# A change to a kernel

A Trainium2 kernel in raw Bass for eight cores. Each change is traced through the code before it is run; then its result is given, and at the end why.

## The inputs

From the reference program:

~~~python
kernel_name = 'mk_recurrent_d1_jaxref_2048_70be0d'
~~~

The reference program's inputs, by name, type and shape, before any split over the cores:

~~~text
L0_attn_x: float32 [4, 4096, 2048]
L0_attn_wq_down: float32 [1536, 2048]
L0_attn_wq_up: float32 [2048, 1536]
L0_attn_wq_rope: float32 [1024, 1536]
L0_attn_q_norm_w: float32 [1536]
L0_attn_wkv_down: float32 [512, 2048]
L0_attn_kv_norm_w: float32 [512]
L0_attn_wkv_up: float32 [4096, 512]
L0_attn_wk_rope: float32 [64, 2048]
L0_attn_wo: float32 [2048, 2048]
L0_ffn_gate_w: float32 [5632, 2048]
L0_ffn_up_w: float32 [5632, 2048]
L0_ffn_down_w: float32 [2048, 5632]
L0_ffn_gate_s: float32 [5632]
L0_ffn_up_s: float32 [5632]
L0_ffn_down_s: float32 [2048]
~~~

## The kernel

This version passes the check below. Parts that the changes do not touch are left out, as marked.

~~~python
import math
import numpy as np
import ml_dtypes
from contextlib import ExitStack
import concourse.bass as bass
import concourse.mybir as mybir
from concourse.bass_utils import run_bass_kernel_spmd
F32 = mybir.dt.float32
BF16 = mybir.dt.bfloat16
AF = mybir.ActivationFunctionType
ALU = mybir.AluOpType
AX = mybir.AxisListType
BF = ml_dtypes.bfloat16
B_, S, D = 4, 4096, 2048
NH, DN, DR, DV = 16, 128, 64, 128
QR, KVR, INTER = 1536, 512, 5632
NDC = D // 128
# ... lines 18 to 23 stand in the diff
THETA = 10000.0
OWN = S // 2
NB = OWN // 128
VS = 132
def _own_rows(par):
    return np.concatenate([np.arange(128) + (2 * i + par) * 128 for i in range(NB)])
# ... lines 30 to 33 left out
def _tiles(mat, rows, cols):
# ... lines 35 to 38 left out
def _prep(inputs):
# ... lines 40 to 68 left out
    for c in range(8):
        b, par = c // 2, c % 2
        own, oth = _own_rows(par), _own_rows(1 - par)
        rows = np.concatenate([own, oth])
# ... lines 73 to 85 left out
class Gate:
    def __init__(self, e):
        self.e = e
        self.passed = {}
    def wait_ge(self, sem, n):
        if n > self.passed.get(sem.name, 0):
            self.e.wait_ge(sem, n)
            self.passed[sem.name] = n
class Tally:
    def __init__(self, sem, step=1):
        self.sem, self.step, self.n = sem, step, 0
    def up(self, ins):
        ins.then_inc(self.sem, self.step)
        self.n += self.step
        return self.n
def rank(keys):
    return {k: i + 1 for i, k in enumerate(keys)}
def r3(ap2d, nchunks):
    return ap2d.rearrange("p (a f) -> p a f", a=nchunks)
LAG = 4
NP, NPT = 4, 6
# ... lines 107 to 112 stand in the diff
    ein = "ExternalInput"
    xk_d = dt("xk", [S, D], F32, ein)
    csk_d = dt("csk", [128, S], F32, ein)
    csq_d = dt("csq", [256, OWN], F32, ein)
    mask_d = dt("mask", [128, 256], BF16, ein)
    wqd_d = dt("wqd", [128, NDC * QR], F32, ein)
# ... lines 119 to 121 left out
    wup_d = dt("wup", [NH * 128, 20 * 128], F32, ein)
    wo_d = dt("woP", [4 * 128, NH * 512], F32, ein)
    gate_d = dt("gateP", [NIC * 128, D], F32, ein)
    up_d = dt("upP", [NIC * 128, D], F32, ein)
    down_d = dt("downP", [4 * 128, NIC * 512], F32, ein)
    qnw_d = dt("qnw", [128, NRQ], F32, ein)
    kvnw_d = dt("kvnw", [128, NRKV], F32, ein)
    gs_d = dt("gs", [128, NIC], F32, ein)
    us_d = dt("us", [128, NIC], F32, ein)
    ds_d = dt("ds", [128, D], F32, ein)
    i16_d = dt("ident16", [128, 128], BF16, ein)
    i32_d = dt("ident32", [128, 128], F32, ein)
    out_d = dt("out", [OWN, D], F32, "ExternalOutput")
    xnscr = dt("xnscr", [4 * 128, NDC * 512], BF16, "Internal")
    kvscr = dt("kvscr", [8 * 128, NRKV * 512], BF16, "Internal")
    qpscr = dt("qpscr", [8 * 128, OWN], BF16, "Internal")
    oscr = dt("oscr", [4 * 128, NH * 512], BF16, "Internal")
# ... lines 139 to 145 stand in the diff
        sems = lambda n, k: [sem(f"{n}{i}") for i in range(k)]
        i16 = sbt("i16", [128, 128], BF16)
        i32 = sbt("i32", [128, 128], F32)
# ... lines 149 to 157 stand in the diff
            sb = lambda n, sh, d: ctx.enter_context(nc.sbuf_tensor(n, sh, d))
            ps = lambda n, sh, d: ctx.enter_context(nc.psum_tensor(n, sh, d))
            wqd = sb("wqd_s", [128, NDC * QR], BF16)
            wkvd = sb("wkvd_s", [128, NDC * KVR], BF16)
            wkr = sb("wkr_s", [128, NDC * 128], BF16)
            qnw = sb("qnw_s", [128, NRQ], F32)
            kvnw = sb("kvnw_s", [128, NRKV], F32)
            xb = [sb(f"xb{i}", [128, D], F32) for i in range(2)]
            xn = [sb(f"xn{i}", [128, D], BF16) for i in range(2)]
            xt = [sb(f"xt{i}", [128, NDC * 512], BF16) for i in range(2)]
            st6 = [sb(f"st6_{i}", [128, 24], F32) for i in range(2)]
            mv = [sb(f"mv{i}", [128, 2], F32) for i in range(2)]
            ln = [sb(f"ln{i}", [128, 6], F32) for i in range(2)]
# ... lines 171 to 183 left out
            consts_in, kvw_in, qw_in = sem("a_consts_in"), sem("a_kvw_in"), sem("a_qw_in")
            x_in, xt_in, cs_in = sems("a_x_in", 2), sems("a_xt_in", 8), sems("a_cs_in", 2)
            xn_out, kv_out = sems("a_xn_out", 2), sem("a_kv_out")
            job_done, sum_done, bc_done = sem("a_job_done"), sem("a_sum_done"), sem("a_bc_done")
            ln_root, xn_done, sq_done = sem("a_ln_root"), sem("a_xn_done"), sem("a_sq_done")
            n_root, rb_done = sem("a_n_root"), sem("a_rb_done")
            add_done = sem("a_add_done")
            ones_set, var_inv, ln_set, freed = sem("a_ones_set"), sem("a_var_inv"), sem("a_ln_set"), sem("a_freed")
            kro_set, n_inv, u_read = sem("a_kro_set"), sem("a_n_inv"), sem("a_u_read")
# ... lines 193 to 491 left out
        sbc = lambda n, sh, d: cctx.enter_context(nc.sbuf_tensor(n, sh, d))
        kk, vv, qn, qp = [None] * 2, [None] * 2, [None] * 2, [None] * 2
        gw, uw = [None] * 2, [None] * 2
# ... lines 495 to 502 left out
        pads_set, hd_in, gu_in = sem("pads_set"), sems("hd_in", 2), sems("gu_in", 2)
        with ExitStack() as ctx:
            sb = lambda n, sh, d: ctx.enter_context(nc.sbuf_tensor(n, sh, d))
# ... lines 506 to 517 left out
            csq_in, wqr_in, qp_out = sem("r_csq_in"), sems("r_wqr_in", 4), sems("r_qp_out", 2)
            kv_in, wup_in, st_out = sems("r_kv_in", 8), sems("r_wup_in", 2), sems("r_st_out", 10)
            rot_mm, rot_set, rot_out = sem("r_rot_mm"), sem("r_rot_set"), sem("r_rot_out")
            piece_mm, act_copy, dve_copy, ones_v = sem("r_piece_mm"), sem("r_act_copy"), sem("r_dve_copy"), sem("r_ones_v")
# ... lines 522 to 527 left out
            def landing(m):
# ... lines 529 to 532 left out
                return r3(stv[k - 6][:], 8)[:, :, 0:128], r3(src[:], 8)
            def load_head(e, h):
                rows = slice(h * 128, (h + 1) * 128)
                i = h % 2
                e.dma_start(out=qn[i][:], in_=qscr[rows, :]).then_inc(hd_in[i], 16)
                for z in range(2):
                    row = ((h // 4) * 2 + z) * 128 + 32 * (h % 4)
                    e.dma_start(out=qp[i][z * 32:(z + 1) * 32, :], in_=qpscr[row:row + 32, :]).then_inc(hd_in[i], 16)
# ... lines 541 to 548 stand in the diff
                e.wait_ge(stage_done, ENGINES)
                for c in range(8):
                    e.dma_start(out=r3(kvcn[:], NRKV)[:, :, c * 512:(c + 1) * 512],
                                in_=r3(kvscr[c * 128:(c + 1) * 128, :], NRKV)).then_inc(kv_in[c], 16)
                for h in range(NH):
                    for k, (kind, c) in enumerate(PIECES):
                        copied(g, h * NPC + k)
                        rows = slice(h * 128, (h + 1) * 128)
                        if kind == "q":
                            dst, src = qscr[rows, c * 512:(c + 2) * 512], stg[k]
                        elif kind == "k":
                            dst, src = kscr[rows, c * 512:(c + 2) * 512], stg[k]
                        else:
                            dst, src = vscr[rows, c * 4 * VS:(c + 2) * 4 * VS], stv[k - 6]
                        e.dma_start(out=dst, in_=src[:]).then_inc(st_out[k], 16)
                        if k == 5:
                            for z in range(2):
                                row = ((h // 4) * 2 + z) * 128
# ... lines 567 to 569 left out
                for k in range(NPC):
                    g.wait_ge(st_out[k], 16 * NH)
                for z in range(2):
                    g.wait_ge(qp_out[z], 16 * NH)
# ... lines 574 to 608 left out
            def r_tensor(e):
                g = Gate(e)
                e.wait_ge(stage_done, ENGINES)
                for h in range(NH):
# ... lines 613 to 623 left out
                    for k, (kind, cc) in enumerate(PIECES):
                        m = h * NPC + k
                        copied(g, m - 3)
                        for z in range(2):
# ... lines 628 to 631 left out
                            if kind == "q":
                                for r in range(NRQ):
                                    mm = e.matmul(bk, W[:, (8 + r) * 128:(9 + r) * 128],
                                                  qraw[:, r * OWN + c * 512:r * OWN + (c + 1) * 512],
                                                  start=(r == 0), stop=(r == NRQ - 1))
                            elif kind == "k":
                                for r in range(NRKV):
                                    mm = e.matmul(bk, W[:, r * 128:(r + 1) * 128],
                                                  kvcn[:, r * S + c * 512:r * S + (c + 1) * 512],
                                                  start=(r == 0), stop=(r == NRKV - 1))
                            else:
                                for u in range(4):
                                    for r in range(NRKV):
                                        k0 = r * S + (c * 4 + u) * 128
                                        mm = e.matmul(bk[:, u * 128:(u + 1) * 128], kvcn[:, k0:k0 + 128],
# ... lines 647 to 653 left out
            def r_vec(e):
# ... lines 655 to 660 left out
                for h in range(NH):
# ... lines 662 to 666 left out
                    e.tensor_tensor(rp[0][:], E[:], cc, ALU.mult).then_inc(rot_set, 1)
                    e.tensor_tensor(rp[3][:], E[:], ss, ALU.mult).then_inc(rot_set, 1)
                    g.wait_ge(rot_mm, 2 * h + 2)
                    e.tensor_tensor(rp[1][:], O[:], ss, ALU.mult).then_inc(rot_set, 1)
                    e.tensor_tensor(rp[2][:], O[:], cc, ALU.mult).then_inc(rot_set, 1)
                    for k in range(1, NPC, 2):
                        m = h * NPC + k
                        dst, src = landing(m)
                        g.wait_ge(st_out[k], 16 * h)
                        g.wait_ge(piece_mm, m + 1)
                        e.tensor_copy(dst, src).then_inc(dve_copy, 1)
                g.wait_ge(rot_set, 4 * NH)
                g.wait_ge(dve_copy, NPC * NH // 2)
                e.nop().then_inc(stage_done, 1)
            @blk.scalar
            def r_scalar(e):
# ... lines 683 to 687 left out
                for h in range(NH):
                    for k in range(0, NPC, 2):
                        m = h * NPC + k
                        dst, src = landing(m)
                        g.wait_ge(st_out[k], 16 * h)
                        g.wait_ge(piece_mm, m + 1)
                        e.activation(dst, src, AF.Copy).then_inc(act_copy, 1)
                g.wait_ge(act_copy, NPC * NH // 2)
                g.wait_ge(csq_in, 32)
# ... lines 697 to 709 stand in the diff
            ps = lambda n, sh, d: ctx.enter_context(nc.psum_tensor(n, sh, d))
            pp = [sbc(f"pp{i}", [128, 1024], BF16) for i in range(NP)]
            pt = [sbc(f"pt{i}", [128, 1024], BF16) for i in range(NPT)]
            ost = [sbc(f"ost{i}", [128, OWN], BF16) for i in range(2)]
            ot = [sbc(f"ot{i}", [128, OWN], BF16) for i in range(2)]
            oacc = [sbc(f"oacc{i}", [128, VS], F32) for i in range(4)]
            nmx = [sbc(f"nmx{i}", [128, 1], F32) for i in range(8)]
            bia = [sbc(f"bia{i}", [128, 1], F32) for i in range(8)]
            fac = [sbc(f"fac{i}", [128, 1], F32) for i in range(8)]
            linv = [sbc(f"linv{i}", [128, 1], F32) for i in range(4)]
# ... lines 720 to 726 stand in the diff
            gu = sbc("gu", [128, NIC], F32)
            ps_s = [ps(f"ps_s{i}", [128, 1024], F32) for i in range(2)]
            ps_o = [ps(f"ps_o{i}", [128, 512], F32) for i in range(2)]
# ... lines 730 to 736 stand in the diff
            gu_mm, th_set, tg_set, h_set, gc_set = sem("b_gu_mm"), sem("b_th_set"), sem("b_tg_set"), sem("b_h_set"), sem("b_gc_set")
            UNITS = []
            for h in range(NH):
                for oi, i in enumerate(BORDER):
                    ns = i // 4 + 1
# ... lines 742 to 744 left out
            PER_H = NU // NH
            LASTU = {h: (h + 1) * PER_H - 1 for h in range(NH)}
            NGU = NIC * 4
            def width(i, s_, ns):
                return 512 if s_ < ns - 1 else 128 * (i % 4 + 1)
            def product_time(n):
                _, i, s_, ns, _ = UNITS[n]
# ... lines 752 to 790 left out
            def b_sync(e):
                g = Gate(e)
                e.wait_ge(stage_done, 2 * ENGINES)
                for ev_ in EVC:
                    if ev_[0] == "S":
                        n = ev_[1]
                        h, i, s_, ns, _ = UNITS[n]
# ... lines 798 to 802 left out
                    elif ev_[0] == "store" and ev_[1] < NH - 1 or ev_ == ("ot", NH - 1):
                        h = ev_[1]
                        g.wait_ge(o_set, (h + 1) * NB)
                        g.wait_ge(o_out[h % 2], 16 * (h // 2))
                        e.dma_start_transpose(out=r3(ot[h % 2][:], NB), in_=ost[h % 2][:]).then_inc(ot_in[h % 2], 16)
                for i in range(2):
                    g.wait_ge(ot_in[i], 16 * (NH // 2))
                e.nop().then_inc(stage_done, 1)
            @blk.gpsimd
            def b_gp(e):
                g = Gate(e)
                e.wait_ge(stage_done, 2 * ENGINES)
                load_gu(e, 1)
                e.memset(qp[1][64:128, :], 0.0).then_inc(pads_set, 1)
                g.wait_ge(pads_set, 2)
                def store_o(h):
# ... lines 819 to 824 stand in the diff
                        h, i = row // NB, BORDER[row % NB]
                        if row % NB == 0:
                            g.wait_ge(ot_in[h % 2], 16 * (h // 2))
                        g.wait_ge(inv_set, row + 1)
                        g.wait_ge(o_set, row)
                        e.tensor_scalar(ost[h % 2][:, i * 128:(i + 1) * 128], oacc[row % 4][:, 0:128],
                                        linv[row % 4][:], None, ALU.mult, ALU.bypass).then_inc(o_set, 1)
                    elif ev_[0] == "load":
                        h = ev_[1]
                        if h >= 2:
                            g.wait_ge(pv_done, LASTU[h - 2] + 1)
                        load_head(e, h)
                    elif ev_[0] == "store" and ev_[1] >= 1:
                        store_o(ev_[1] - 1)
                    elif ev_[0] == "U":
# ... lines 840 to 860 stand in the diff
                g = Gate(e)
                e.wait_ge(stage_done, 2 * ENGINES)
                for ev_ in EVC:
                    if ev_[0] == "S":
                        n = ev_[1]
                        h, i, s_, ns, _ = UNITS[n]
# ... lines 867 to 872 left out
                        P = r3(ps_s[n % 2][:], 2)
                        diag = s_ == ns - 1
                        qs = slice(i * 128, (i + 1) * 128)
                        ks = [slice(z * OWN + s_ * 512, z * OWN + s_ * 512 + w) for z in range(2)]
# ... lines 877 to 879 left out
                        for z in range(2):
                            mm = e.matmul(P[:, z, 0:w], qp[h % 2][:, qs], kro[:, ks[z]],
                                          start=False, stop=not diag, skip_group_check=True)
                        if diag:
                            for z in range(2):
                                mm = e.matmul(P[:, z, w - 128:w], i16[:], mask[:, z * 128:(z + 1) * 128],
                                              start=False, stop=True, skip_group_check=True)
                        mm.then_inc(sc_done, 1)
                    elif ev_[0] == "PV":
                        n = ev_[1]
                        h, i, s_, ns, _ = UNITS[n]
# ... lines 891 to 895 left out
                        for j in range(2 * nt):
                            kt = (j // nt) * NB + s_ * 4 + j % nt
                            mm = e.matmul(ps_o[n % 2][:, 0:129], pt[n % NPT][:, j * 128:(j + 1) * 128],
                                          V[:, kt, 0:129], start=(j == 0), stop=(j == 2 * nt - 1))
                        mm.then_inc(pv_done, 1)
                    elif ev_[0] in ("G", "U"):
                        u = ev_[1]
                        i, hf = u // 4, u % 4
                        if ev_[0] == "G":
# ... lines 905 to 907 left out
                            bk, W = ps_g, gw[i % 2]
                        else:
                            g.wait_ge(h_set, u)
                            bk, W = ps_u, uw[i % 2]
                        for dc in range(NDC):
                            mm = e.matmul(bk[:], W[:, dc * 128:(dc + 1) * 128], xc[hf][:, dc * 512:(dc + 1) * 512],
# ... lines 914 to 919 left out
            def b_vec(e):
# ... lines 921 to 923 left out
                e.tensor_scalar(gh[:], gs[:], 0.5, None, ALU.mult, ALU.bypass).then_inc(gc_set, 1)
                g.wait_ge(gc_set, 1)
                e.tensor_tensor(gu[:], gh[:], us[:], ALU.mult).then_inc(gc_set, 1)
                g.wait_ge(gc_set, 2)
                for ev_ in EVC:
                    if ev_[0] == "S":
                        n = ev_[1]
                        h, i, s_, ns, _ = UNITS[n]
# ... lines 932 to 934 left out
                        e.tensor_reduce(nmx[n % 8][:], r3(ps_s[n % 2][:], 2)[:, :, 0:w], AX.XY, ALU.max,
                                        negate=True)._wait_ge(sc_done, n + 1).then_inc(max_set, 1)
# ... lines 937 to 942 left out
                        b._wait_ge(max_set, n + 1).then_inc(bia_set, 1)
                    elif ev_[0] == "merge":
                        n = ev_[1]
                        h, i, s_, ns, row = UNITS[n]
                        A = oacc[row % 4]
                        O = ps_o[n % 2]
                        if s_ == 0:
                            g.wait_ge(o_set, row - 3)
                            e.tensor_copy(A[:, 0:129], O[:, 0:129])._wait_ge(pv_done, n + 1).then_inc(merged, 1)
                        else:
                            g.wait_ge(act_done, FAC[n])
                            g.wait_ge(merged, n)
                            e.scalar_tensor_tensor(A[:, 0:129], A[:, 0:129], fac[n % 8][:], O[:, 0:129],
                                                   ALU.mult, ALU.add)._wait_ge(pv_done, n + 1).then_inc(merged, 1)
                        if s_ == ns - 1:
# ... lines 958 to 971 stand in the diff
                g.wait_ge(h_set, NGU)
                e.nop().then_inc(stage_done, 1)
            @blk.scalar
            def b_scalar(e):
                g = Gate(e)
                e.wait_ge(stage_done, 2 * ENGINES)
                for out_, in_ in ((gs, gs_d), (us, us_d)):
                    e.dma_start(out=out_[:], in_=in_).then_inc(gs_in, 16)
# ... lines 980 to 982 left out
                for ev_ in EVC:
                    if ev_[0] == "S":
                        n = ev_[1]
                        h, i, s_, ns, _ = UNITS[n]
# ... lines 987 to 989 left out
                        e.activation(r3(pp[n % NP][:, 0:2 * w], 2), r3(ps_s[n % 2][:], 2)[:, :, 0:w], AF.Exp,
                                     bias=bia[n % 8][:], scale=scq[:, i:i + 1])._wait_ge(
                                         bia_set, n + 1).then_inc(act_done, 1)
                        if s_ > 0:
                            g.wait_ge(merged, n - 7)
                            e.activation(fac[n % 8][:], bia[(n - 1) % 8][:], AF.Exp, bias=bia[n % 8][:],
                                         scale=-1.0).then_inc(act_done, 1)
# ... lines 997 to 1003 stand in the diff
                for c in range(4):
# ... lines 1005 to 1140 stand in the diff
    maps, metas = _prep(inputs)
    if "nc" not in _BUILD_CACHE:
        _BUILD_CACHE["nc"] = build()
    nc = _BUILD_CACHE["nc"]
    res = run_bass_kernel_spmd(nc, maps, core_ids=list(range(8)))
    y = np.empty((B_, S, D), dtype=np.float32)
# ... lines 1147 to 1149 left out
~~~

## The check

Each version is built for the chip and then run in the instruction-level simulator with its race detector on. The run must end, and the outputs must be finite and agree with the reference within bounds. A version can fail by a data race, a semaphore race, a deadlock, NaN or inf, wrong values, a read of memory that it has not written, or a refusal by the build. The simulator fills memory that was never written with NaN and refuses most reads of bytes that still belong to an earlier tile.

## Change 1, to the kernel above

~~~diff
--- before.py
+++ after.py
@@ -18,6 +18,7 @@
 NRQ = QR // 128
 NRKV = KVR // 128
 NIC = INTER // 128
+NHC = NIC // 2
 SCALE = 1.0 / math.sqrt(DN + DR)
 EPS_LN, EPS_RMS = 1e-5, 1e-6
 NEG = -1.0e30
@@ -107,6 +108,8 @@
 BORDER = [15, 0, 14, 1, 13, 2, 12, 3, 11, 4, 10, 5, 9, 6, 8, 7]
 CSEQ = [0, 4, 1, 5, 2, 6, 3, 7]
 ENGINES = 5
+IORD = [i + z * NHC for i in range(NHC) for z in range(2)]
+A11, A12, A22, S1, S2, S3, S4 = range(7)
 def build():
     nc = bass.Bass("TRN2", target_bir_lowering=False)
     dt = lambda name, shape, dtype, kind: nc.dram_tensor(name, shape, dtype, kind=kind).ap()
@@ -139,7 +142,7 @@
     qscr = dt("qscr", [NH * 128, OWN], BF16, "Internal")
     kscr = dt("kscr", [NH * 128, S], BF16, "Internal")
     vscr = dt("vscr", [NH * 128, 32 * VS], BF16, "Internal")
-    hscr = dt("hscr", [2 * 128, NIC * 1024], BF16, "Internal")
+    hscr = dt("hscr", [7 * 128, NHC * 1024], BF16, "Internal")
     with ExitStack() as gctx:
         sbt = lambda n, sh, d: gctx.enter_context(nc.sbuf_tensor(n, sh, d))
         sem = lambda n: gctx.enter_context(nc.semaphore(n))
@@ -149,9 +152,10 @@
         ones = sbt("ones", [128, 128], F32)
         mask = sbt("mask_s", [128, 256], BF16)
         scq = sbt("scq", [128, NB], F32)
-        kro = sbt("kro", [128, S], BF16)
         stage_done = sem("stage_done")
         blk = gctx.enter_context(nc.Block())
+        kctx = gctx.enter_context(ExitStack())
+        kro = kctx.enter_context(nc.sbuf_tensor("kro", [128, S], BF16))
         rctx = gctx.enter_context(ExitStack())
         qraw = rctx.enter_context(nc.sbuf_tensor("qraw", [128, NRQ * OWN], BF16, side="right"))
         with ExitStack() as ctx:
@@ -541,8 +545,9 @@
                 e.dma_start(out=kk[i][:], in_=kscr[rows, :]).then_inc(hd_in[i], 16)
                 e.dma_start(out=vv[i][:], in_=vscr[rows, :]).then_inc(hd_in[i], 16)
             def load_gu(e, i):
-                e.dma_start(out=gw[i % 2][:], in_=gate_d[i * 128:(i + 1) * 128, :]).then_inc(gu_in[i % 2], 16)
-                e.dma_start(out=uw[i % 2][:], in_=up_d[i * 128:(i + 1) * 128, :]).then_inc(gu_in[i % 2], 16)
+                r0 = IORD[i] * 128
+                e.dma_start(out=gw[i % 2][:], in_=gate_d[r0:r0 + 128, :]).then_inc(gu_in[i % 2], 16)
+                e.dma_start(out=uw[i % 2][:], in_=up_d[r0:r0 + 128, :]).then_inc(gu_in[i % 2], 16)
             @blk.sync
             def r_sync(e):
                 g = Gate(e)
@@ -697,13 +702,15 @@
                 e.nop().then_inc(stage_done, 1)
         rctx.close()
         dctx = gctx.enter_context(ExitStack())
-        dw = [dctx.enter_context(nc.sbuf_tensor(f"dw{i}", [128, 4 * 512], BF16, side="right")) for i in range(4)]
-        dw_in = sems("d_dw_in", 4)
-        def load_dw(e, q):
-            blk_, pc = q // 11, q % 11
-            db = blk_ % 4
-            e.dma_start(out=dw[q % 4][:], in_=down_d[db * 128:(db + 1) * 128, pc * 2048:(pc + 1) * 2048]).then_inc(
-                dw_in[q % 4], 16)
+        PIECE = [(0, 4), (4, 10), (10, 16), (16, 22)]
+        NPI = len(PIECE)
+        PIECE_OF = {ic: k for k, (a, b) in enumerate(PIECE) for ic in range(a, b)}
+        b11 = [dctx.enter_context(nc.sbuf_tensor(f"b11_{k}", [128, (PIECE[k][1] - PIECE[k][0]) * 512], BF16, side="right"))
+               for k in range(2)]
+        b11_in = sems("d_b11_in", NPI)
+        def load_piece(e, tile, sem_, db, half, k):
+            a, b = (half * NHC + ic for ic in PIECE[k])
+            e.dma_start(out=tile[k][:], in_=down_d[db * 128:(db + 1) * 128, a * 512:b * 512]).then_inc(sem_, 16)
         with ExitStack() as ctx:
             head_tiles(1)
             sb = lambda n, sh, d: ctx.enter_context(nc.sbuf_tensor(n, sh, d))
@@ -720,7 +727,8 @@
             xc = [sbc(f"xc{i}", [128, NDC * 512], BF16) for i in range(4)]
             th = [sbc(f"th{i}", [128, 512], F32) for i in range(2)]
             tg = sbc("tg", [128, 512], F32)
-            hst = [sbc(f"hst{i}", [128, 1024], BF16) for i in range(3)]
+            hst = [sbc(f"hst{i}", [128, 1024], BF16) for i in range(4)]
+            hs2, hs3 = sbc("hs2", [128, 1024], BF16), sbc("hs3", [128, 1024], BF16)
             gs = sbc("gs_s", [128, NIC], F32)
             us = sbc("us_s", [128, NIC], F32)
             gh = sbc("gh", [128, NIC], F32)
@@ -730,7 +738,7 @@
             ps_g = ps("ps_g", [128, 512], F32)
             ps_u = ps("ps_u", [128, 512], F32)
             p_in, xc_in, gs_in = sems("b_p_in", NPT), sems("b_xc_in", 4), sem("b_gs_in")
-            ot_in, o_out, h_out = sems("b_ot_in", 2), sems("b_o_out", 2), sems("b_h_out", 3)
+            ot_in, o_out, h_out, hs_set = sems("b_ot_in", 2), sems("b_o_out", 2), sems("b_h_out", 7), sem("b_hs_set")
             sc_done, pv_done, act_done = sem("b_sc_done"), sem("b_pv_done"), sem("b_act_done")
             max_set, bia_set, merged, inv_set = sem("b_max_set"), sem("b_bia_set"), sem("b_merged"), sem("b_inv_set")
             o_set = sem("b_o_set")
@@ -819,6 +827,30 @@
                     g.wait_ge(ot_in[h % 2], 16 * (h // 2 + 1))
                     dst = oscr.rearrange("(g p) (h f) -> p g h f", p=128, h=NH)
                     e.dma_start(out=dst[:, :, h, :], in_=r3(ot[h % 2][:], 4)).then_inc(o_out[h % 2], 16)
+                def put_h(j, quad, tile):
+                    e.dma_start(out=hscr[j * 128:(j + 1) * 128, quad * 1024:(quad + 1) * 1024],
+                                in_=tile[:]).then_inc(h_out[j], 16)
+                def store_h(quad, k):
+                    if k != 1:
+                        put_h((A11, None, A12, A22)[k], quad, hst[k])
+                def store_sums(quad):
+                    n = 4 * quad
+                    a11, a21, a12, a22 = hst
+                    g.wait_ge(h_out[S3], 16 * quad)
+                    e.tensor_tensor(hs3[:], a11[:], a21[:], ALU.subtract).then_inc(hs_set, 1)
+                    g.wait_ge(hs_set, n + 1)
+                    put_h(S3, quad, hs3)
+                    e.tensor_tensor(a21[:], a21[:], a22[:], ALU.add).then_inc(hs_set, 1)
+                    g.wait_ge(hs_set, n + 2)
+                    put_h(S1, quad, a21)
+                    g.wait_ge(h_out[S2], 16 * quad)
+                    e.tensor_tensor(hs2[:], a21[:], a11[:], ALU.subtract).then_inc(hs_set, 1)
+                    g.wait_ge(hs_set, n + 3)
+                    put_h(S2, quad, hs2)
+                    g.wait_ge(h_out[A11], 16 * (quad + 1))
+                    e.tensor_tensor(a11[:], a12[:], hs2[:], ALU.subtract).then_inc(hs_set, 1)
+                    g.wait_ge(hs_set, n + 4)
+                    put_h(S4, quad, a11)
                 for ev_ in EVC:
                     if ev_[0] == "norm":
                         row = ev_[1]
@@ -840,21 +872,21 @@
                         u = ev_[1]
                         i, hf = u // 4, u % 4
                         if hf % 2 == 1:
-                            t = u // 2
                             g.wait_ge(h_set, u + 1)
-                            e.dma_start(out=hscr[(hf // 2) * 128:(hf // 2 + 1) * 128, i * 1024:(i + 1) * 1024],
-                                        in_=hst[t % 3][:]).then_inc(h_out[t % 3], 16)
+                            store_h(u // 8, u // 2 % 4)
+                        if hf == 3 and i % 2 == 1:
+                            store_sums(u // 8)
                         if hf == 3 and i + 2 < NIC:
                             load_gu(e, i + 2)
-                        if hf == 3 and i >= NIC - 4:
-                            load_dw(e, i - (NIC - 4))
+                        if hf == 3 and i >= NIC - 2:
+                            load_piece(e, b11, b11_in[i - (NIC - 2)], 0, 0, i - (NIC - 2))
                 if NH % 2 == 0:
                     store_o(NH - 2)
                 store_o(NH - 1)
                 for i in range(2):
                     g.wait_ge(o_out[i], 16 * (NH // 2))
-                for t in range(3):
-                    g.wait_ge(h_out[t], 16 * len(range(t, NGU // 2, 3)))
+                for j in range(7):
+                    g.wait_ge(h_out[j], 16 * NHC)
                 e.nop().then_inc(stage_done, 1)
             @blk.tensor
             def b_tensor(e):
@@ -958,14 +990,15 @@
                             e.reciprocal(linv[row % 4][:], A[:, 128:129])._wait_ge(merged, n + 1).then_inc(inv_set, 1)
                     elif ev_[0] == "U":
                         u = ev_[1]
-                        i, t = u // 4, u // 2
+                        i, quad, k = IORD[u // 4], u // 8, u // 2 % 4
                         g.wait_ge(th_set, u + 1)
                         g.wait_ge(h_set, u)
                         e.scalar_tensor_tensor(tg[:], th[u % 2][:], 1.0, ps_g[:], ALU.add, ALU.mult).then_inc(tg_set, 1)
                         if u % 2 == 0:
-                            g.wait_ge(h_out[t % 3], 16 * (t // 3))
+                            g.wait_ge(h_out[(S4, S1, A12, A22)[k]], 16 * quad)
+                            g.wait_ge(hs_set, 4 * quad)
                         g.wait_ge(tg_set, u + 1)
-                        e.scalar_tensor_tensor(hst[t % 3][:, (u % 2) * 512:(u % 2 + 1) * 512], ps_u[:], gu[:, i:i + 1],
+                        e.scalar_tensor_tensor(hst[k][:, (u % 2) * 512:(u % 2 + 1) * 512], ps_u[:], gu[:, i:i + 1],
                                                tg[:], ALU.mult, ALU.mult)._wait_ge(gu_mm, 2 * u + 2).then_inc(h_set, 1)
                 g.wait_ge(merged, NU)
                 g.wait_ge(inv_set, NH * NB)
@@ -997,7 +1030,7 @@
                     elif ev_[0] == "G":
                         u = ev_[1]
                         g.wait_ge(tg_set, u - 1)
-                        e.activation(th[u % 2][:], ps_g[:], AF.Tanh, scale=gh[:, u // 4:u // 4 + 1])._wait_ge(
+                        e.activation(th[u % 2][:], ps_g[:], AF.Tanh, scale=gh[:, IORD[u // 4]:IORD[u // 4] + 1])._wait_ge(
                             gu_mm, 2 * u + 1).then_inc(th_set, 1)
                 g.wait_ge(act_done, n_act)
                 g.wait_ge(th_set, NGU)
@@ -1005,136 +1038,297 @@
                     g.wait_ge(xc_in[c], 16)
                 e.nop().then_inc(stage_done, 1)
         cctx.close()
+        kctx.close()
         with ExitStack() as ctx:
             sb = lambda n, sh, d: ctx.enter_context(nc.sbuf_tensor(n, sh, d))
             ps = lambda n, sh, d: ctx.enter_context(nc.psum_tensor(n, sh, d))
-            hdn = sb("hdn", [128, NIC * 1024], BF16)
-            oc = [sb(f"oc{i}", [128, NH * 512], BF16) for i in range(2)]
+            piece = lambda n, ks: [sb(f"{n}_{k}", [128, (PIECE[k][1] - PIECE[k][0]) * 512], BF16) for k in ks]
+            b11 = b11 + piece("b11", range(2, NPI))
+            b12, b21, b22 = (piece(n, range(NPI)) for n in ("b12", "b21", "b22"))
+            NA = 10
+            ar = [sb(f"ar{i}", [128, 1024], BF16) for i in range(NA)]
+            oc = [sb(f"oc{i}", [128, NH * 256], BF16) for i in range(2)]
             wo = sb("wo_s", [128, NH * 512], BF16)
             ds = sb("ds_s", [128, D], F32)
-            yt = [sb(f"yt{i}", [128, 512], F32) for i in range(8)]
+            ya, yb, yc = ([sb(f"y{z}{i}", [128, 512], F32) for i in range(8)] for z in "abc")
             xo = [sb(f"xo{i}", [128, 512], F32) for i in range(4)]
             bk = [ps(f"bk{i}", [128, 512], F32) for i in range(8)]
-            ds_in, oc_in, wo_in, hd2_in = sem("d_ds_in"), sems("d_oc_in", 2), sem("d_wo_in"), sems("d_hdn_in", 11)
+            b12_in, b21_in, b22_in = sem("d_b12_in"), sem("d_b21_in"), sem("d_b22_in")
+            ds_in, wo_in, oc_in, ar_in = sem("d_ds_in"), sem("d_wo_in"), sems("d_oc_in", 2), sems("d_ar_in", NA)
             xo_in, out_out = sems("d_xo_in", 4), sems("d_out_out", 8)
-            d_mm, w_mm, dw_used = sem("d_d_mm"), sem("d_w_mm"), sem("d_dw_used")
-            y_set, t_set, r_set, fin = sem("d_y_set"), sem("d_t_set"), sem("d_r_set"), sem("d_fin")
-            def used(g, q):
-                b_, j = q // 11, q % 11
-                if j == 10:
-                    g.wait_ge(d_mm, 8 * b_ + 8)
+            bank_mm, ar_used = sem("d_bank_mm"), sem("d_ar_used")
+            p1_kept, bank_read, b_set = sem("d_p1_kept"), sem("d_bank_read"), sem("d_b_set")
+            y_set, silu_set, fin = sem("d_y_set"), sem("d_silu_set"), sem("d_fin")
+            GROUPS = [(0, 4)] + [(a, a + 2) for a in range(4, 18, 2)] + [(18, 22)]
+            NG = len(GROUPS)
+            LEFT = {"P1": A11, "P2": A12, "P3": S4, "P4": A22, "P5": S1, "P6": S2, "P7": S3}
+            RIGHT = {"P1": b11, "P2": b21, "P3": b22, "P4": b21, "P5": b11, "P6": b11, "P7": b12}
+            RIGHT_SUM = {"P6": "T2", "P7": "T3", "P4": "T4", "P5": "T1"}
+            OPENS = ("P1", "P6", "P5")
+            PASSES = ["P1", "P2", "W11", "P6", "P7", "P4", "W21", "P5", "P3", "W22", "W12"]
+            STEPS = [(p, name) for p in range(2) for name in PASSES]
+            HOLD = {"W11": yb, "W21": ya, "W22": yc, "W12": yb}
+            BANK = rank([(p, name, tt) for p, name in STEPS for tt in range(8)])
+            READ = rank([(p, name, tt) for p, name in STEPS if name not in ("P1", "P2") for tt in range(8)])
+            USED = rank([(p, name, gi) for p, name in STEPS if name[0] == "P" for gi in range(NG - 1)])
+            BSET = rank([(p, t, c) for p in range(2) for t in ("T3", "T2", "T4", "T1") for c in range(NHC // 2)])
+            YS = rank([(p, w, tt) for p in range(2) for w in ("W11", "W21", "W22", "W12") for tt in range(8)])
+            CHUNK = {k: i for i, k in enumerate((p, name, ic) for p, name in STEPS if name[0] == "P" for ic in range(NHC))}
+            GROUP_OF = {ic: gi for gi, (a, b) in enumerate(GROUPS) for ic in range(a, b)}
+            CHUNKS = list(CHUNK)
+            OC = {k: i for i, k in enumerate((p, name, pr) for p, name in STEPS if name[0] == "W" for pr in range(4))}
+            OCS = list(OC)
+            BEFORE = {k: STEPS[i - 1] for i, k in enumerate(STEPS) if i > 0}
+            def cols(p, w):
+                db = p + (2 if w[2] == "2" else 0)
+                return slice(db * 512, (db + 1) * 512)
+            def rows(w, tt):
+                r0 = (1024 if w[1] == "2" else 0) + tt * 128
+                return slice(r0, r0 + 128)
+            def two(tile, c):
+                k = PIECE_OF[2 * c]
+                a = (2 * c - PIECE[k][0]) * 512
+                return tile[k][:, a:a + 1024]
+            def one(tile, ic):
+                k = PIECE_OF[ic]
+                a = (ic - PIECE[k][0]) * 512
+                return tile[k][:, a:a + 512]
+            def used(g, p, name, gi):
+                if gi < NG - 1:
+                    g.wait_ge(ar_used, USED[p, name, gi])
                 else:
-                    g.wait_ge(dw_used, 10 * b_ + j + 1)
-            def place(k):
-                b_, tt = k // 8, k % 8
-                row = (b_ // 4) * 1024 + tt * 128
-                return slice(row, row + 128), slice((b_ % 4) * 512, (b_ % 4 + 1) * 512)
+                    g.wait_ge(bank_mm, BANK[p, name, 7])
+            def passed(g, p, name):
+                g.wait_ge(bank_mm, BANK[p, name, 7])
             @blk.sync
             def c_sync(e):
                 g = Gate(e)
                 e.wait_ge(stage_done, 3 * ENGINES)
-                for g2 in range(2):
-                    for j in range(11):
-                        if g2 == 1:
-                            used(g, 33 + j)
-                        e.dma_start(out=hdn[:, j * 4096:(j + 1) * 4096],
-                                    in_=hscr[g2 * 128:(g2 + 1) * 128, j * 4096:(j + 1) * 4096]).then_inc(hd2_in[j], 16)
-                    for k in range(0, 24) if g2 == 0 else range(24, 64):
-                        rows, cols = place(k)
-                        g.wait_ge(fin, k + 1)
-                        e.dma_start(out=out_d[rows, cols], in_=yt[k % 8][:]).then_inc(out_out[k % 8], 16)
-                for i in range(8):
-                    e.wait_ge(out_out[i], 16 * 8)
+                for p, name in STEPS:
+                    if name[0] == "P":
+                        j = LEFT[name]
+                        for ic in range(NHC):
+                            n = CHUNK[p, name, ic]
+                            if n >= NA:
+                                pp_, pn, pic = CHUNKS[n - NA]
+                                used(g, pp_, pn, GROUP_OF[pic])
+                            e.dma_start(out=ar[n % NA][:], in_=hscr[j * 128:(j + 1) * 128, ic * 1024:(ic + 1) * 1024]).then_inc(
+                                ar_in[n % NA], 16)
+                    else:
+                        for pr in range(4):
+                            n = OC[p, name, pr]
+                            gq, f = (2 if name[1] == "2" else 0) + pr // 2, (pr % 2) * 256
+                            if n >= 2:
+                                op, ow, opr = OCS[n - 2]
+                                g.wait_ge(bank_mm, BANK[op, ow, 2 * opr + 1])
+                            e.dma_start(out=r3(oc[n % 2][:], NH),
+                                        in_=r3(oscr[gq * 128:(gq + 1) * 128, :], NH)[:, :, f:f + 256]).then_inc(
+                                            oc_in[n % 2], 16)
             @blk.gpsimd
             def c_gp(e):
                 g = Gate(e)
                 e.wait_ge(stage_done, 3 * ENGINES)
-                def load_wo(b_, z):
-                    db = b_ % 4
-                    g.wait_ge(w_mm, 8 * b_)
-                    e.dma_start(out=wo[:, z * 2048:(z + 1) * 2048],
-                                in_=wo_d[db * 128:(db + 1) * 128, z * 2048:(z + 1) * 2048]).then_inc(wo_in, 16)
-                for q in range(4, 88):
-                    used(g, q - 4)
-                    load_dw(e, q)
-                    if (q - 4) % 11 in (1, 3, 5, 6):
-                        load_wo((q - 4) // 11, (1, 3, 5, 6).index((q - 4) % 11))
+                def load_wo(db):
+                    for z in range(4):
+                        e.dma_start(out=wo[:, z * 2048:(z + 1) * 2048],
+                                    in_=wo_d[db * 128:(db + 1) * 128, z * 2048:(z + 1) * 2048]).then_inc(wo_in, 16)
+                for k in range(2, NPI):
+                    load_piece(e, b11, b11_in[k], 0, 0, k)
+                for k in range(NPI):
+                    load_piece(e, b21, b21_in, 0, 1, k)
+                for k in range(NPI):
+                    load_piece(e, b12, b12_in, 2, 0, k)
+                    load_piece(e, b22, b22_in, 2, 1, k)
+                load_wo(0)
+                passed(g, 0, "P7")
+                for k in range(NPI):
+                    load_piece(e, b12, b12_in, 3, 0, k)
+                passed(g, 0, "P4")
+                for k in range(NPI):
+                    load_piece(e, b21, b21_in, 1, 1, k)
+                passed(g, 0, "W21")
+                load_wo(2)
+                passed(g, 0, "P5")
+                for k in range(NPI):
+                    load_piece(e, b11, b11_in[k], 1, 0, k)
+                passed(g, 0, "P3")
+                for k in range(NPI):
+                    load_piece(e, b22, b22_in, 3, 1, k)
+                passed(g, 0, "W12")
+                load_wo(1)
+                passed(g, 1, "W21")
+                load_wo(3)
             @blk.tensor
             def c_tensor(e):
                 g = Gate(e)
                 e.wait_ge(stage_done, 3 * ENGINES)
-                for b_ in range(8):
-                    g2 = b_ // 4
-                    for ic in range(NIC):
-                        q = b_ * 11 + ic // 4
-                        if ic % 4 == 0:
-                            g.wait_ge(dw_in[q % 4], 16 * (q // 4 + 1))
-                            g.wait_ge(hd2_in[ic // 4], 16 * (g2 + 1))
+                def bank_ready(p, name, tt):
+                    if (p, name) in BEFORE:
+                        q, prev = BEFORE[p, name]
+                        if prev == "P1":
+                            g.wait_ge(p1_kept, 8 * q + tt + 1)
+                        elif prev == "P2":
+                            g.wait_ge(y_set, YS[q, "W11", tt])
+                        else:
+                            g.wait_ge(bank_read, READ[q, prev, tt])
+                for p, name in STEPS:
+                    if name[0] == "P":
+                        for gi, (a, b) in enumerate(GROUPS):
+                            for ic in range(a, b):
+                                n = CHUNK[p, name, ic]
+                                g.wait_ge(ar_in[n % NA], 16 * (n // NA + 1))
+                                if name == "P1":
+                                    g.wait_ge(b11_in[PIECE_OF[ic]], 16 * (p + 1))
+                                elif name == "P2":
+                                    g.wait_ge(b21_in, 16 * NPI * (p + 1))
+                                elif name == "P3":
+                                    g.wait_ge(b22_in, 16 * NPI * (p + 1))
+                                else:
+                                    g.wait_ge(b_set, BSET[p, RIGHT_SUM[name], ic // 2])
+                            for tt in range(8):
+                                if a == 0:
+                                    bank_ready(p, name, tt)
+                                for ic in range(a, b):
+                                    n = CHUNK[p, name, ic]
+                                    mm = e.matmul(bk[tt][:], ar[n % NA][:, tt * 128:(tt + 1) * 128], one(RIGHT[name], ic),
+                                                  start=(name in OPENS and ic == 0), stop=(ic == NHC - 1),
+                                                  skip_group_check=True)
+                                if b == NHC:
+                                    mm.then_inc(bank_mm, 1)
+                            if b < NHC:
+                                mm.then_inc(ar_used, 1)
+                    else:
+                        g.wait_ge(wo_in, 64 * (2 * p + (2 if name[2] == "2" else 1)))
                         for tt in range(8):
-                            if ic == 0:
-                                g.wait_ge(r_set, 8 * (b_ - 1) + tt + 1)
-                            mm = e.matmul(bk[tt][:], hdn[:, ic * 1024 + tt * 128:ic * 1024 + (tt + 1) * 128],
-                                          dw[q % 4][:, (ic % 4) * 512:(ic % 4 + 1) * 512],
-                                          start=(ic == 0), stop=(ic == NIC - 1))
-                            if ic == NIC - 1:
-                                mm.then_inc(d_mm, 1)
-                        if ic % 4 == 3 and ic < NIC - 1:
-                            mm.then_inc(dw_used, 1)
-                    g.wait_ge(wo_in, 64 * (b_ + 1))
-                    for tt in range(8):
-                        g.wait_ge(oc_in[tt // 4], 16 * (g2 + 1))
-                        g.wait_ge(y_set, 8 * b_ + tt + 1)
-                        for hh in range(NH):
-                            mm = e.matmul(bk[tt][:], oc[tt // 4][:, hh * 512 + (tt % 4) * 128:hh * 512 + (tt % 4 + 1) * 128],
-                                          wo[:, hh * 512:(hh + 1) * 512], start=(hh == 0), stop=(hh == NH - 1))
-                        mm.then_inc(w_mm, 1)
+                            n = OC[p, name, tt // 2]
+                            g.wait_ge(oc_in[n % 2], 16 * (n // 2 + 1))
+                            bank_ready(p, name, tt)
+                            for hh in range(NH):
+                                f = hh * 256 + (tt % 2) * 128
+                                mm = e.matmul(bk[tt][:], oc[n % 2][:, f:f + 128], wo[:, hh * 512:(hh + 1) * 512],
+                                              start=(hh == 0), stop=(hh == NH - 1), skip_group_check=True)
+                            mm.then_inc(bank_mm, 1)
             @blk.vector
             def c_vec(e):
                 g = Gate(e)
                 e.wait_ge(stage_done, 3 * ENGINES)
                 g.wait_ge(ds_in, 16)
-                for b_ in range(8):
-                    k0, db = 8 * b_, b_ % 4
+                def put(p, t, c, dst, in0, in1, op):
+                    g.wait_ge(b_set, BSET[p, t, c] - 1)
+                    e.tensor_tensor(two(dst, c), two(in0, c), two(in1, c), op).then_inc(b_set, 1)
+                def t3(p, c):
+                    g.wait_ge(b12_in, 16 * NPI * (p + 1))
+                    g.wait_ge(b22_in, 16 * NPI * (p + 1))
+                    put(p, "T3", c, b12, b22, b12, ALU.subtract)
+                def t2(p, c):
+                    passed(g, p, "P1")
+                    g.wait_ge(b_set, BSET[p, "T3", c])
+                    put(p, "T2", c, b11, b12, b11, ALU.add)
+                def t4(p, c):
+                    passed(g, p, "P2")
+                    g.wait_ge(b_set, BSET[p, "T2", c])
+                    put(p, "T4", c, b21, b21, b11, ALU.subtract)
+                def t1(p, c):
+                    passed(g, p, "P6")
+                    g.wait_ge(b_set, BSET[p, "T4", c])
+                    put(p, "T1", c, b11, b22, b11, ALU.subtract)
+                def add_kept(p, name, tt, out_, kept):
+                    if name in ("P6", "P7"):
+                        g.wait_ge(out_out[tt], 16 * (4 * p + 1))
+                    if name in ("P5", "P3"):
+                        g.wait_ge(bank_read, READ[p, "P7" if name == "P5" else "P6", tt])
+                    else:
+                        g.wait_ge(p1_kept, 8 * p + tt + 1)
+                    g.wait_ge(bank_mm, BANK[p, name, tt])
+                    e.tensor_tensor(out_[tt][:], bk[tt][:], kept[tt][:], ALU.add).then_inc(bank_read, 1)
+                def scale(p, name, w, tt):
+                    Y = HOLD[w][tt]
+                    g.wait_ge(bank_read, READ[p, name, tt])
+                    e.tensor_tensor(Y[:], Y[:], ds[:, cols(p, w)], ALU.mult).then_inc(y_set, 1)
+                def finish(p, w, tt):
+                    Y = HOLD[w][tt]
+                    k = YS[p, w, tt]
+                    g.wait_ge(silu_set, k)
+                    g.wait_ge(bank_mm, BANK[p, w, tt])
+                    e.tensor_tensor(Y[:], bk[tt][:], Y[:], ALU.mult).then_inc(bank_read, 1)
+                    g.wait_ge(xo_in[(k - 1) % 4], 16 * ((k - 1) // 4 + 1))
+                    g.wait_ge(bank_read, READ[p, w, tt])
+                    e.tensor_tensor(Y[:], Y[:], xo[(k - 1) % 4][:], ALU.add).then_inc(fin, 1)
+                def added(p, name, w):
+                    for tt in range(9):
+                        if tt < 8:
+                            add_kept(p, name, tt, HOLD[w], HOLD[w])
+                        if tt > 0:
+                            scale(p, name, w, tt - 1)
+                C2 = NHC // 2
+                for p in range(2):
+                    for c in range(C2):
+                        t3(p, c)
+                    for c in range(C2):
+                        t2(p, c)
                     for tt in range(8):
-                        g.wait_ge(out_out[tt], 16 * b_)
-                        g.wait_ge(d_mm, k0 + tt + 1)
-                        e.tensor_tensor(yt[tt][:], bk[tt][:], ds[:, db * 512:(db + 1) * 512],
-                                        ALU.mult).then_inc(y_set, 1)
+                        g.wait_ge(out_out[tt], 64 * p)
+                        g.wait_ge(bank_mm, BANK[p, "P2", tt])
+                        e.tensor_tensor(yb[tt][:], bk[tt][:], ds[:, cols(p, "W11")], ALU.mult).then_inc(y_set, 1)
                     for tt in range(8):
-                        k = k0 + tt
-                        g.wait_ge(t_set, k + 1)
-                        g.wait_ge(w_mm, k + 1)
-                        e.tensor_tensor(yt[tt][:], bk[tt][:], yt[tt][:], ALU.mult).then_inc(r_set, 1)
-                        g.wait_ge(xo_in[k % 4], 16 * (k // 4 + 1))
-                        g.wait_ge(r_set, k + 1)
-                        e.tensor_tensor(yt[tt][:], yt[tt][:], xo[k % 4][:], ALU.add).then_inc(fin, 1)
+                        t4(p, tt)
+                        if tt < C2 - 8:
+                            t4(p, 8 + tt)
+                        finish(p, "W11", tt)
+                    for tt in range(8):
+                        add_kept(p, "P6", tt, yb, ya)
+                    for c in range(C2):
+                        t1(p, c)
+                    for tt in range(8):
+                        add_kept(p, "P7", tt, yc, ya)
+                    added(p, "P4", "W21")
+                    for tt in range(8):
+                        finish(p, "W21", tt)
+                    added(p, "P5", "W22")
+                    added(p, "P3", "W12")
+                    for w in ("W22", "W12"):
+                        for tt in range(8):
+                            finish(p, w, tt)
             @blk.scalar
             def c_scalar(e):
                 g = Gate(e)
                 e.wait_ge(stage_done, 3 * ENGINES)
+                KEYS = list(YS)
                 def load_x(k):
-                    rows, cols = place(k)
-                    g.wait_ge(fin, k - 3)
-                    e.dma_start(out=xo[k % 4][:], in_=xk_d[rows, cols]).then_inc(xo_in[k % 4], 16)
-                def load_oc(gq):
-                    e.dma_start(out=oc[gq % 2][:], in_=oscr[gq * 128:(gq + 1) * 128, :]).then_inc(oc_in[gq % 2], 16)
+                    p, w, tt = KEYS[k]
+                    if k >= 4:
+                        g.wait_ge(fin, k - 3)
+                    e.dma_start(out=xo[k % 4][:], in_=xk_d[rows(w, tt), cols(p, w)]).then_inc(xo_in[k % 4], 16)
+                def silu(p, w):
+                    for tt in range(8):
+                        Y = HOLD[w][tt]
+                        g.wait_ge(y_set, YS[p, w, tt])
+                        e.activation(Y[:], Y[:], AF.Silu).then_inc(silu_set, 1)
+                def store(p, w):
+                    for tt in range(8):
+                        k = YS[p, w, tt]
+                        g.wait_ge(fin, k)
+                        e.dma_start(out=out_d[rows(w, tt), cols(p, w)], in_=HOLD[w][tt][:]).then_inc(out_out[tt], 16)
+                        if k + 3 < 64:
+                            load_x(k + 3)
                 e.dma_start(out=ds[:], in_=ds_d).then_inc(ds_in, 16)
-                load_oc(0)
-                load_oc(1)
                 for k in range(4):
                     load_x(k)
-                for b_ in range(8):
-                    k0 = 8 * b_
+                for p in range(2):
                     for tt in range(8):
-                        g.wait_ge(y_set, k0 + tt + 1)
-                        e.activation(yt[tt][:], yt[tt][:], AF.Silu).then_inc(t_set, 1)
-                    for tt in range(8):
-                        if k0 + tt + 4 < 64:
-                            load_x(k0 + tt + 4)
-                    if b_ == 3:
-                        g.wait_ge(w_mm, 32)
-                        load_oc(2)
-                        load_oc(3)
+                        g.wait_ge(out_out[tt], 64 * p)
+                        g.wait_ge(bank_mm, BANK[p, "P1", tt])
+                        e.activation(ya[tt][:], bk[tt][:], AF.Copy).then_inc(p1_kept, 1)
+                    silu(p, "W11")
+                    store(p, "W11")
+                    silu(p, "W21")
+                    store(p, "W21")
+                    silu(p, "W22")
+                    silu(p, "W12")
+                    store(p, "W22")
+                    store(p, "W12")
+                for tt in range(8):
+                    e.wait_ge(out_out[tt], 16 * 8)
     return nc
 _BUILD_CACHE = {}
 def kernel(**inputs):
~~~

### Trace

1. The diff in its order, no judgement.
   - `NHC` = 22, `IORD` = 0,22,1,23,…; `A11`…`S4` = 0…6. `hscr` becomes 7·128 rows of 22·1024 bf16.
   - `kro` moves into `kctx`, closed before the last phase.
   - `load_gu`, the tanh scale and the `gu` column index through `IORD`.
   - The `dw` tiles become two `b11` pieces on the right side; `load_piece` and `b11_in` are new.
   - `hst` goes from 3 to 4 tiles, plus `hs2`, `hs3`; `h_out` has 7 semaphores, `hs_set` is new.
   - Pool gains `put_h`, `store_h`, `store_sums`.
   - The last phase is rewritten as passes P1–P7 and W11–W12, with new counters `BANK`, `READ`, `USED`, `BSET`, `YS`.

2. Space in the last phase, bytes per partition. Four B matrices at 22·1024 = 22528 give 90112. `ar` 20480, `oc` 16384, `wo` 16384, `ds` 8192, `ya/yb/yc` 49152, `xo` 8192: 208896 together. The constants `i16`, `i32`, `ones`, `mask`, `scq` add 256+512+512+512+64 = 1856. The sum 210752 is below the about 208 KiB that the Trainium skill's SBUF page gives as usable. In the attention phase the left side grows by 2048+4096 = 6144 and the right shrinks from 16384 to 10240, so the net change is zero.

3. Does `store_sums` overwrite a tile still being stored? Quad 0: `hs3` is formed from `a11`, `a21`; `a21` is overwritten after `g.wait_ge(hs_set, n + 1)`; `a11` is overwritten only after `g.wait_ge(h_out[A11], 16 * (quad + 1))` and after `hs_set` reaches 3. At quad 10, VectorE refills `hst[0]` after `h_out[S4]` ≥ 160 and `hs_set` ≥ 40, so both the store and Pool's reads have ended. `hst[1]` is guarded by S1, `hst[2]` and `hst[3]` by A12 and A22. At quad 21 the last waits are 16·22 = 352 on all seven semaphores, matching 22 stores each. Each semaphore has one store in flight. The operands are bf16 SBUF tiles, legal on Pool.

4. Is the index mapping right? u = 8·quad + 2k + {0,1}; even i gives inter half 0 with k = 0, 1 (the two token halves), odd i gives inter half 1 with k = 2, 3. That agrees with `a11, a21, a12, a22 = hst`.

5. Algebra. T3 = B22−B12, T2 = T3+B11, T4 = B21−T2, T1 = B22−T2 = B12−B11. P1+P2 gives C11. `yb` = P6+P1, `yc` = P6+P7+P1, `ya` = P6+P7+P4+P1 = C21; then `yc` + P5 = C22 and `yb` + P5 + P3 = C12. P2, P7, P4 and P3 open with `start=False`, so they add to the bank. The skill's PSUM page says bits stay set after the last-matmul flag and permits a synchronised read mid-group. The products are consistent.

6. `ar` slots: `USED` counts eight non-final groups per pass, as PE increments `ar_used` where `b < NHC`; the final group uses `bank_mm`. Chunk 10 reuses slot 0 after group 0 of P1 ends. A group needs at most 4 of the 10 slots. This part can move forward.

7. VectorE's `b_set` stream. `BSET` ranks p, then `("T3", "T2", "T4", "T1")`, then c in `range(NHC // 2)` = 0…10. For p = 0: T3 is 1–11, T2 is 12–22, T4 is 23–33, T1 is 34–44. `put` begins with `g.wait_ge(b_set, BSET[p, t, c] - 1)`, so it demands that every lower rank has already incremented. Only `put`, on VectorE, increments `b_set`.
   - T3: c = 0 waits 0, c = 10 waits 10; issue is in c order, ending at 11.
   - T2: c = 0 waits 11, c = 10 waits 21; ending at 22.

8. Is T4 issued in rank order too? The loop reads
   `t4(p, tt)`
   `if tt < C2 - 8:` `t4(p, 8 + tt)`
   `finish(p, "W11", tt)`
   with C2 = 11, so the issue order of c is 0, 8, 1, 9, 2, 10, 3, 4, 5, 6, 7. That differs from the rank order.
   - tt = 0, c = 0: rank 23, wait 22, met by T2. `b_set` becomes 23.
   - tt = 0, c = 8: `t4` first waits for P2 passed (done) and `b_set` ≥ BSET[T2, 8] = 20 (done). Then `put` waits for `b_set` ≥ BSET[T4, 8] − 1 = 31 − 1 = 30.
   At that point 11 + 11 + 1 = 23 increments exist in the whole program so far.

9. Could anything else lift `b_set` to 30? The seven missing increments are T4 for c = 1…7, which stand later in the same VectorE stream: c = 1 comes after `finish(0, "W11", 0)`, itself after the blocked wait. The `Gate` does not skip the wait, since its recorded value is 22. The wait stands in VectorE's own program, so no later VectorE instruction is reached. No schedule changes this; the wait depends on its own successors.

10. Consequences elsewhere. PE can compute W11 but stops at P6, whose `bank_ready` needs `bank_read` from `finish(p, "W11", tt)`; none is issued. ScalarE finishes its W11 silu and waits on `fin` ≥ 1 in `store`. Sync waits for `ar` or `oc` slots, Pool in `passed(g, 0, "P7")`. Every engine ends up waiting on VectorE.

11. Remaining places, briefly. `y_set`, `silu_set` and `fin` follow W11, W21, W22, W12 on all engines. `READ` order matches VectorE's order. `out_out` at 16·(4p+1) guards the reuse of `yb`, and 64·p guards all three y sets. `wo` waits of 64 to 256 match loads 0, 2, 1, 3. Casting loads are issued from Pool, as the skill's DMA page requires. Reloads of `b12`, `b21`, `b11`, `b22` follow their last reading pass. Nothing there fails before step 8.

12. Weighing: the memory accesses traced are ordered and the space fits. The wait of `t4(0, 8)` for 30 with 23 available is certain on every schedule and comes in the first of the two passes over p. The forecast is that the run hangs in the last phase, with VectorE blocked on `b_set`.

Verdict before the run: it deadlocks (chance of passing: 3 in 100).

### Result

The version deadlocked.

~~~text
DeadlockException: Deadlock detected!
simulate(): machine quiescent with 5 timeline(s) still parked — deadlock:
  Core 0: DVE waits for an instruction of its own.
  Core 0: DVE is stuck at I-38731 (EventSemaphore, just before kernel.py:1218): d_b_set (Sem250) is 23 and must be >= 30. DVE I-38732 (TensorTensor, kernel.py:1218) would add 1, but comes 1 instruction after this wait, on the same engine; 64 more instructions would add to it.
  Core 0: PL is stuck at I-34547 (EventSemaphore, just before kernel.py:713): d_bank_mm (Sem246) is 24 and must be >= 40. PE I-35323 (Matmult, kernel.py:1193) would add 1, but comes 182 instructions after I-35141, where PE is stuck; 151 more instructions would add to it.
  Core 0: ACT is stuck at I-39586 (EventSemaphore, just before kernel.py:1311): d_fin (Sem253) is 0 and must be >= 1. DVE I-38738 (TensorTensor, kernel.py:1256) would add 1, but comes 7 instructions after I-38731, where DVE is stuck; 63 more instructions would add to it.
  Core 0: PE is stuck at I-35141 (EventSemaphore, just before kernel.py:1193): d_bank_read (Sem249) is 0 and must be >= 1. DVE I-38735 (TensorTensor, kernel.py:1253) would add 1, but comes 4 instructions after I-38731, where DVE is stuck; 143 more instructions would add to it.
  Core 0: SP is stuck at I-34126 (EventSemaphore, just before kernel.py:1115): d_ar_used (Sem247) is 16 and must be >= 17. PE I-35180 (Matmult, kernel.py:1193) would add 1, but comes 39 instructions after I-35141, where PE is stuck; 95 more instructions would add to it.
~~~

## Trying a fix

Step 8 found this fault: DVE stands at the `put` of `t4(0, 8)`, with `d_b_set` at 23 against 30. The other four stuck engines follow. Issuing T4 in `BSET` order cures it and keeps the counts for PE and `t1`.

~~~diff
--- before.py
+++ after.py
@@ -1272,7 +1272,6 @@
                         e.tensor_tensor(yb[tt][:], bk[tt][:], ds[:, cols(p, "W11")], ALU.mult).then_inc(y_set, 1)
                     for tt in range(8):
-                        t4(p, tt)
-                        if tt < C2 - 8:
-                            t4(p, 8 + tt)
+                        for c in range(tt * C2 // 8, (tt + 1) * C2 // 8):
+                            t4(p, c)
                         finish(p, "W11", tt)
                     for tt in range(8):
~~~

With `C2` = 11 the eight ranges split 0 to 10 without gap or repeat, so each `put` waits only for sums already issued. T3, T2 and T1 already run in order, and no count or byte total changes. What the hang hid is the rest of the last phase: the in-place sums, the reloads for p = 1 and the rounding of bf16 sums against the bounds. The waits recount cleanly; rounding is the main doubt. Chance of passing: 87 in 100.

The patched version passed the check.

The run confirms the forecast: the hang is gone, and the order it hid and the bf16 rounding pass the check (not run on a chip). The patch cures the fault and adds no wait. The sums stay interleaved with `finish(p, "W11", tt)`, with none of the change given up, though c = 8 now comes just before the seventh `finish`. Another place to mend is `BSET`, by ranking T4 in issue order.

## Why change 1 failed

`put` waits for its own rank minus one, and VectorE alone raises `b_set`, so every sum must be issued in `BSET` order; otherwise the wait stands before the increments it needs. The rule comes from the code and the message. Before the change there were no such sums and no `b_set`. A chip would hang too: the Trainium skill's page on debugging hangs names unsatisfiable semaphore waits as a cause (not run).

The trace in hindsight. The forecast was right, and steps 7 to 9 decided it.

Step 9 holds in "since its recorded value is 22": before the blocked `put`, `t4` also calls `g.wait_ge(b_set, BSET[p, "T2", c])` with c = 8, but this needs only 20, so the recorded value stays 22 and the wait for 30 is emitted.

Step 10 is borne out for all four other engines. The conclusions of steps 3 to 6 and 11 are supported by the run of the patched version, which keeps those lines.

To carry over. When a change numbers one engine's increments by a ranked key list and each instruction waits for its rank minus one, write out the issue order of every loop over those keys, interleaved ones above all, and compare it with the rank order.
